# A change to a kernel

A Trainium2 kernel in raw Bass. Each change is traced through the code before it is run; then its result is given, and at the end why.

## The inputs

From the reference program:

~~~python
kernel_name = 'mk_flamingo_gated_d1_seqx_r8_7cd998'
~~~

The reference program's inputs, by name, type and shape:

~~~text
x: float32 [32, 56, 128]
ctx_1024: float32 [32, 1500, 128]
g_xattn: float32 [1]
g_ffn: float32 [1]
L0_xattn_qkv_w: float32 [384, 128]
L0_xattn_qkv_b: float32 [384]
L0_xattn_sa_out_w: float32 [128, 128]
L0_xattn_sa_out_b: float32 [128]
L0_xattn_in_proj_w: float32 [384, 128]
L0_xattn_in_proj_b: float32 [384]
L0_xattn_mha_out_w: float32 [128, 128]
L0_xattn_mha_out_b: float32 [128]
L0_xattn_lin1_w: float32 [512, 128]
L0_xattn_lin1_b: float32 [512]
L0_xattn_lin2_w: float32 [128, 512]
L0_xattn_lin2_b: float32 [128]
L0_xattn_ln1_g: float32 [128]
L0_xattn_ln1_b: float32 [128]
L0_xattn_ln2_g: float32 [128]
L0_xattn_ln2_b: float32 [128]
L0_xattn_ln3_g: float32 [128]
L0_xattn_ln3_b: float32 [128]
L0_ffn_router_w: float32 [4, 128, 4]
L0_ffn_router_b: float32 [4, 4]
L0_ffn_ln_g: float32 [4, 4, 128]
L0_ffn_ln_b: float32 [4, 4, 128]
L0_ffn_w1: float32 [4, 4, 128, 512]
L0_ffn_b1: float32 [4, 4, 512]
L0_ffn_w2: float32 [4, 4, 512, 128]
L0_ffn_b2: float32 [4, 4, 128]
~~~

## The kernel

This version passes the check below. Parts that the changes do not touch are left out, as marked.

~~~python
import concourse.bass as bass
from concourse import mybir
from contextlib import ExitStack
B, NQ, NKEY, C = 32, 56, 1500, 128
HEADS, HD = 8, 16
FF = 512
LAYERS, EXPERTS = 4, 4
TOK = B * NQ
P = 128
TP = PAIR = 2 * NQ
TILES = TOK // TP
KT, KP = 12, 125
QW = HEADS * NQ
NCH = 4
TPS = KT // NCH
SW = TPS * KP
RW = NKEY // TPS
CB = 8
CW = CB * NQ
CHUNKS = TOK // CW
CT = CW // TP
FT = FF // P
MS = 64.0
IS = 1024.0
COLUMNS = 8 + FT + LAYERS * EXPERTS
ROWS = 3 * P + LAYERS * EXPERTS + 2
EPS = 1e-5
WS = 64.0
def flamingo_block(nc, x, ctx_n, ctx_t, squares, columns, per_head, rows, dense, moe_columns, w1, w2, b2, out):
    f32, f16 = mybir.dt.float32, mybir.dt.float16
    ALU, ACT, AX = mybir.AluOpType, mybir.ActivationFunctionType, mybir.AxisListType
    add, sub, mul = ALU.add, ALU.subtract, ALU.mult
    es = ExitStack()
    with es:
        def sb(name, shape, dt=f32):
            return es.enter_context(nc.sbuf_tensor(name, shape, dt))
        def sem(name):
            return es.enter_context(nc.semaphore(name))
# ... lines 39 to 61 left out
        b1_s = moe_columns_s[:, 2 * LAYERS * EXPERTS:].rearrange("p (l k) -> p l k", l=LAYERS)
        rw_hi = sb("rw_hi", [P, LAYERS * EXPERTS], f16)
        rw_lo = sb("rw_lo", [P, LAYERS * EXPERTS], f16)
        rw_sum = sb("rw_sum", [P, LAYERS, EXPERTS])
        m_sa = sb("m_sa", [P, P])
        a_qk = sb("a_qk", [P, HEADS, P])
        a_vo = sb("a_vo", [P, HEADS, P])
        q_bias = sb("q_bias", [P, HEADS])
        x_tm = sb("x_tm", [P, TILES, P])
        y_tm = sb("y_tm", [P, TILES, P])
        z_tm = sb("z_tm", [P, TILES, P])
        f_t = sb("f_t", [P, TOK])
        stats = sb("stats", [P, CT, 6])
        mv = sb("mv", [P, CT, 2])
        ln_var, ln_neg, ln_scale, ln_shift = (sb(n, [P, 3, TILES]) for n in ("ln_var", "ln_neg", "ln_scale", "ln_shift"))
        q_region = sb("q_region", [P, B * QW])
        q_parts = q_region[:, :].bitcast(f16).rearrange("p (b s w) -> p b s w", b=B, s=2)
        ctx_sum = q_region[:, :].rearrange("p (b h n) -> p b h n", b=B, h=HEADS)
        n32 = [v[:].rearrange("p t c -> p (t c)")[:, 0:KT * P] for v in (y_tm, z_tm)]
        t32 = [sb(f"t32_{i}", [P, NKEY]) for i in range(2)]
        n_hi = [sb(f"n_hi{i}", [P, KT, P], f16) for i in range(2)]
        n_lo = [sb(f"n_lo{i}", [P, KT, P], f16) for i in range(2)]
        TPAD = NKEY + 4
        t_hi = [sb(f"t_hi{i}", [P, TPAD], f16) for i in range(2)]
        t_lo = [sb(f"t_lo{i}", [P, TPAD], f16) for i in range(2)]
        p32 = [sb(f"p32_{i}", [P, TPS, QW]) for i in range(2)]
        p_hi = [sb(f"p_hi{i}", [P, TPS, QW], f16) for i in range(2)]
        p_lo = [sb(f"p_lo{i}", [P, TPS, QW], f16) for i in range(2)]
        nmax = sb("nmax", [P, NCH])
        shift_d = [sb(f"shift_d{i}", [P, QW], f16) for i in range(2)]
        p_sum = [sb(f"p_sum{i}", [P, QW]) for i in range(2)]
        inv_sum = sb("inv_sum", [P, NCH])
        inv_parts = sb("inv_parts", [P, 2, NCH], f16)
        inv_diag = sb("inv_diag", [P, 2, QW], f16)
        w1_raw = sb("w1_raw", [P, EXPERTS, FF])
        w2_raw = sb("w2_raw", [P, EXPERTS * FT, P])
        def part(buf, words, dt=f32):
            v = buf[:].rearrange("p a b -> p (a b)") if len(buf.shape) == 3 else buf[:]
            v = v[:, 0:words] if v.dtype is f32 else v[:, 0:2 * words].bitcast(f32)
            return v if dt is f32 else v.bitcast(dt)
        def region(chunk, words, dt=f32, at=0):
            v = q_region[:, chunk * CB * QW + at:chunk * CB * QW + at + words]
            return v if dt is f32 else v.bitcast(dt)
        EW, HW = EXPERTS * FF // 2, FT * CW
        ffh = [region(c, HW).rearrange("p (q n) -> p q n", q=FT) for c in range(CHUNKS)]
        xt_hi, xt_lo = region(0, TOK // 2, f16, HW), region(0, TOK // 2, f16, HW + TOK // 2)
        h32 = [region(1 + i, HW, at=HW).rearrange("p (q n) -> p q n", q=FT) for i in range(2)]
        h_hi = [region(0, HW // 2, f16, i * HW // 2).rearrange("p (q n) -> p q n", q=FT) for i in range(2)]
        h_lo = [region(1, HW // 2, f16, i * HW // 2).rearrange("p (q n) -> p q n", q=FT) for i in range(2)]
        w1_hi = [part(p32[0], EW, f16), region(2, EW, f16)]
        w1_lo = [part(p32[1], EW, f16), region(3, EW, f16)]
        w2_hi = [part(t32[0], EW, f16), region(3, EW, f16, EW)]
        w2_lo = [part(t32[1], EW, f16), region(3, EW, f16, 2 * EW)]
        y_grp, z_grp = (part(p_hi[i], CT * P).rearrange("p (t c) -> p t c", t=CT) for i in (1, 0))
        b2_raw = [part(v, EXPERTS * P) for v in (n_lo[0], n_lo[1], t_lo[0], t_lo[1])]
        b2_parts = [part(v, EXPERTS * P, f16)[:, k * EXPERTS * P:(k + 1) * EXPERTS * P] for v in n_hi for k in range(2)]
        b1_fold = [sb(f"b1_fold{i}", [P, EXPERTS * FT]) for i in range(2)]
        te = [TP, CT, EXPERTS]
        pairs = [TP, CT, EXPERTS, EXPERTS]
        e_stats_s = sb("e_stats_s", [P, CT, 6])
        (m_sum, m_diff, v_sum, e_neg, e_mean, e_var, e_scale, e_shift, gap) = (
            sb(n, [P, CT]) for n in ("m_sum", "m_diff", "v_sum", "e_neg", "e_mean", "e_var", "e_scale", "e_shift", "gap"))
        lg, rank, best, second, picked, halves = (
            sb(n, [P, CT, EXPERTS]) for n in ("lg", "rank", "best", "second", "picked", "halves"))
        e_stds, lg_biases = sb("e_stds", [P, 2, CT]), sb("lg_biases", [P, 2, CT, EXPERTS])
        larger, equal = sb("larger", [P, CT, EXPERTS, EXPERTS]), sb("equal", [P, CT, EXPERTS, EXPERTS])
        lower = sb("lower", [P, EXPERTS, EXPERTS])
        comb_s = sb("comb_s", [P, CHUNKS, CT, EXPERTS])
        psum = es.enter_context(nc.psum_tensor("psum", [P, 8, 512], f32))
        bank = [psum[:, i, :] for i in range(8)]
        max_scores = psum[0:PAIR, 0:TPS, 0:RW]
        x_loaded = [sem(f"x_loaded{c}") for c in range(CHUNKS)]
        fold_loaded, w_loaded, moe_loaded = (sem(n) for n in ("fold_loaded", "w_loaded", "moe_loaded"))
        t_loaded = [sem(f"t_loaded{i}") for i in range(2)]
        n_loaded = [sem(f"n_loaded{i}") for i in range(2)]
        w1_loaded, w2_loaded = sem("w1_loaded"), sem("w2_loaded")
        consts_made, pool_step = sem("consts_made"), sem("pool_step")
        vec_step = sem("vec_step")
        heads_folded = sem("heads_folded")
        folds_mm, folds_done, gates_done, rows_gated = (sem(n) for n in ("folds_mm", "folds_done", "gates_done", "rows_gated"))
        var_ready, scale_ready, normed = ([sem(f"{n}{k}") for k in range(5)] for n in ("var_ready", "scale_ready", "normed"))
        y_tr, y_tr_evac, sa_mm, sa_added, z_tr, z_tr_evac = (sem(n) for n in ("y_tr", "y_tr_evac", "sa_mm", "sa_added", "z_tr", "z_tr_evac"))
        q_mm, q_hi_done, q_lo_done = sem("q_mm"), sem("q_hi_done"), sem("q_lo_done")
        max_mm, max_read, shift_ready = sem("max_mm"), sem("max_read"), sem("shift_ready")
        score_mm, phi_done, plo_done, p_added = sem("score_mm"), sem("phi_done"), sem("plo_done"), sem("p_added")
        pv_mm, ctx_copied, p_sum_mm, inv_ready, inv_diag_ready = (sem(n) for n in ("pv_mm", "ctx_copied", "p_sum_mm", "inv_ready", "inv_diag_ready"))
        inv_mm, sum_done = sem("inv_mm"), sem("sum_done")
        thi_done, tlo_done, nhi_done, nlo_done = sem("thi_done"), sem("tlo_done"), sem("nhi_done"), sem("nlo_done")
        x_biased = sem("x_biased")
        ca_mm, ca_added, ca_back, x2_tr, x2_tr_evac = (sem(n) for n in ("ca_mm", "ca_added", "ca_back", "x2_tr", "x2_tr_evac"))
        ff_back = sem("ff_back")
        ff1_mm, ff1_act, ff2_mm, ff2_added = sem("ff1_mm"), sem("ff1_act"), sem("ff2_mm"), sem("ff2_added")
        w_split, b1_mm, b1_done = sem("w_split"), sem("b1_mm"), sem("b1_done")
        b2_cleared, b2_loaded, b2_ready = sem("b2_cleared"), sem("b2_loaded"), sem("b2_ready")
        hid_mm, gelu_done, hhi_done, hlo_done = sem("hid_mm"), sem("gelu_done"), sem("hhi_done"), sem("hlo_done")
        y_mm, acc_done, y_saved = sem("y_mm"), sem("acc_done"), sem("y_saved")
        e_stats, e_normed, e_step, route_step = (sem(n) for n in ("e_stats", "e_normed", "e_step", "route_step"))
        xt_mm, xthi_done, xtlo_done, logit_mm = (sem(n) for n in ("xt_mm", "xthi_done", "xtlo_done", "logit_mm"))
        lg_ready, gap_ready, gate_tanh, comb_ready = (sem(n) for n in ("lg_ready", "gap_ready", "gate_tanh", "comb_ready"))
        out_ready, out_stored = sem("out_ready"), sem("out_stored")
        fold_loads = [(per_head_s[:], per_head), (squares_s[:], squares), (columns_s[:], columns),
                      (rows_s[:], rows.to_broadcast([P, ROWS]))]
        LN_IN, LN_ONE, LN_TWO, LN_THREE, LN_OUTER = range(5)
        LN_SLOT = (0, 1, 0, 1, 2)
        BR = 32
        def chunk(c):
            return slice(CT * c, CT * (c + 1)) if is_int(c) else bass.ds(c * CT, CT)
        def tiles_of(bank_i):
            return bank[bank_i][0:TP, :].rearrange("p (t c) -> p t c", t=CT)
        def last_count(l, g, e):
            return g * EXPERTS + (CHUNKS * EXPERTS * l + e)
        def expert_groups(engine, body):
            for l in range(LAYERS):
                peeled = 2 if l == LAYERS - 1 else 1
                for g in range(peeled):
                    body(l, g)
                with engine.Fori(peeled, CHUNKS) as g:
                    body(l, g)
        def chained(engine, s, base):
            done = [0]
            def link(ins):
                done[0] += 1
                ins.then_inc(s, 1)
                engine.wait_ge(s, base + done[0])
            return link
        def router_terms(m):
            slot = m % 2 if is_int(m) and m < CHUNKS else 0
            return e_stds[0:TP, slot, :], lg_biases[0:TP, slot, :, :]
        def follower(l, g):
            if is_int(g, 0):
                return CHUNKS * l + CHUNKS - 1, l, CHUNKS - 1
            if l == LAYERS - 1:
                return None
            return g + (CHUNKS * (l + 1) - 1), l + 1, g - 1
        block = es.enter_context(nc.Block())
        def seq_pairs(engine, step):
            step(0, 0)
            step(1, 1)
            with engine.Fori(1, B // 2 - 1) as i:
                for par in range(2):
                    step(i * 2 + par, par)
            step(B - 2, 0)
            step(B - 1, 1)
        def is_int(b, v=None):
            return type(b) is int and (v is None or b == v)
        def before(b, par, j):
            return (b, par, j - 1) if j else (b - 1, 1 - par, NCH - 1)
        ADDS = KT - 1
        def adds(b, j):
            return b * ADDS + (TPS * (j + 1) - 1)
        def context_sums(b):
            return ctx_sum[:, b, :, :] if is_int(b) else ctx_sum[:, bass.ds(b, 1), :, :].rearrange("p o h n -> p (o h) n")
        @block.sync
        def _(sp):
# ... lines 216 to 220 left out
            def load_t(b, par):
                if not is_int(b) or b >= 2:
                    sp.wait_ge(tlo_done, (b - 1) * NCH)
                sp.dma_start(t32[par][:], ctx_t[b] if is_int(b) else ctx_t[bass.ds(b, 1), :, :].rearrange("o p n -> (o p) n")).then_inc(t_loaded[par], 16)
            def load_n(b, par):
                if not is_int(b) or b >= 2:
                    sp.wait_ge(nlo_done, b - 1)
                else:
                    sp.wait_ge(z_tr, CHUNKS)
                sp.dma_start(n32[par][0:KP, :], ctx_n[b] if is_int(b) else ctx_n[bass.ds(b, 1), :, :].rearrange("o p n -> (o p) n")).then_inc(n_loaded[par], 16)
# ... lines 231 to 255 left out
        def _(pool):
            steps = [0]
            def step(ins):
                steps[0] += 1
                ins.then_inc(pool_step, 1)
                pool.wait_ge(pool_step, steps[0])
# ... lines 262 to 272 left out
            for i in range(2):
                nc.gpsimd.memset(t_hi[i][:, NKEY:TPAD], 0.0).then_inc(consts_made, 1)
                nc.gpsimd.memset(t_lo[i][:, NKEY:TPAD], 0.0).then_inc(consts_made, 1)
            T = nc.gpsimd.tensor_tensor
            def scale(k, c):
                at = LN_SLOT[k], slice(CT * c, CT * (c + 1))
                pool.wait_ge(var_ready[k], c + 1)
                step(T(ln_scale[0:TP, *at], ln_var[0:TP, *at], neghalf[0:TP, :], ALU.pow))
                T(ln_shift[0:TP, *at], ln_neg[0:TP, *at], ln_scale[0:TP, *at], mul).then_inc(scale_ready[k], 1)
# ... lines 282 to 288 left out
            def split_piece(l, k):
                s, e = l % 2, k % EXPERTS
                first = k < EXPERTS
                raw = w1_raw[:, e, :] if first else w2_raw[:, e * FT:(e + 1) * FT, :].rearrange("p q c -> p (q c)")
                hi, lo = (w1_hi[s], w1_lo[s]) if first else (w2_hi[s], w2_lo[s])
                cols = slice(e * FF, (e + 1) * FF)
                gain = moe_g_s[:, EXPERTS * l + e:EXPERTS * l + e + 1] if first else 1.0
                nc.gpsimd.tensor_scalar(hi[:, cols], raw, gain, WS, mul, mul)
                step(nc.gpsimd.tensor_scalar(raw, raw, gain, WS, mul, mul))
                last = nc.gpsimd.tensor_tensor(lo[:, cols], raw, hi[:, cols], sub)
                last.then_inc(w_split, 1)
            def split_share(l, g):
                for k in (2 * g, 2 * g + 1):
                    split_piece(l, k)
            def split_ready(l):
                if l == 0:
                    pool.wait_ge(moe_loaded, 16)
                pool.wait_ge(w1_loaded, 16 * (l + 1))
                pool.wait_ge(w2_loaded, 16 * (l + 1))
                pool.wait_ge(b1_mm, l + 1)
                if l == 0:
                    pool.wait_ge(tlo_done, B * NCH)
                elif l == 1:
                    pool.wait_ge(ff2_mm, CHUNKS)
                else:
                    pool.wait_ge(y_mm, CHUNKS * EXPERTS * (l - 1))
            def split_n(b, par):
                pool.wait_ge(nhi_done, b + 1)
                nc.gpsimd.tensor_tensor(n_lo[par][0:KP, :, :].rearrange("p t c -> p (t c)"), n32[par][0:KP, :],
                                        n_hi[par][0:KP, :, :].rearrange("p t c -> p (t c)"), sub).then_inc(nlo_done, 1)
            def sequence(b, par):
                total = p_sum[par][0:KP, :]
                for j in range(NCH):
                    for i in range(TPS):
                        t = TPS * j + i
                        if t == 0:
                            continue
                        pool.wait_ge(phi_done, b * KT + (t + 1))
                        tile = p32[j % 2][0:KP, i, :]
                        if t == 1:
                            if not (is_int(b) and b < 2):
                                pool.wait_ge(p_sum_mm, b - 1)
                            nc.gpsimd.tensor_tensor(total, p32[0][0:KP, 0, :], tile, add).then_inc(p_added, 1)
                        else:
                            pool.wait_ge(p_added, b * ADDS + (t - 1))
                            nc.gpsimd.tensor_tensor(total, total, tile, add).then_inc(p_added, 1)
                    if j == 1 and not is_int(b, B - 1):
                        split_n(b + 1, 1 - par)
                    if is_int(b, B - 1):
                        if j == 0:
                            split_ready(0)
                        for k in ((0,), (1,), (), (2, 3))[j]:
                            split_piece(0, EXPERTS + k)
# ... lines 342 to 346 left out
            TS = nc.gpsimd.tensor_scalar
            E_LINKS = 6
# ... lines 349 to 374 left out
            PIECES = ((0, 1), (2,), (3,), (), ())
# ... lines 376 to 387 left out
            def group(l, g):
                f = follower(l, g)
                if f is None:
                    return
                if l == 0 and g == 0:
                    normalise_e(f[0], f[1], lambda i: y_tm[0:TP, CT * f[2] + i, :])
# ... lines 394 to 406 left out
        def _(act):
            for dst, src in fold_loads:
                act.dma_start(dst, src).then_inc(fold_loaded, 16)
            def normalise(k, c, src, dst):
                act.wait_ge(scale_ready[k], c + 1)
                for i in range(CT):
                    t = CT * c + i
                    last = nc.scalar.activation(dst[0:TP, t, :], src(t, i), ACT.Identity, bias=ln_shift[0:TP, LN_SLOT[k], t:t + 1],
                                                scale=ln_scale[0:TP, LN_SLOT[k], t:t + 1])
                last.then_inc(normed[k], 1)
            def gained(c, bank_i, gain, s):
                a = {} if gain is None else {"scale": gain[:, 0:1], "bias": gain[:, 1:2]}
                nc.scalar.activation(f_t[:, c * CW:(c + 1) * CW], bank[bank_i][:, 0:CW], ACT.Identity, **a).then_inc(s, 1)
            def high_queries(c, h0, h1):
                for h in range(h0, h1):
                    k = c * HEADS + h
                    act.wait_ge(q_mm, k + 1)
                    nc.scalar.activation(q_parts[:, c * CB:(c + 1) * CB, 0, h * NQ:(h + 1) * NQ],
                                         bank[4 + k % 4][:, 0:CW].rearrange("p (b n) -> p b n", b=CB), ACT.Identity,
                                         bias=q_bias[:, h:h + 1]).then_inc(q_hi_done, 1)
            def split_t(b, par, j):
                if j == 0:
                    act.wait_ge(t_loaded[par], 16 * (b // 2 + 1) if is_int(b) else (b - par) * 8 + 16)
                nc.scalar.copy(t_hi[par][:, j * SW:(j + 1) * SW], t32[par][:, j * SW:(j + 1) * SW]).then_inc(thi_done, 1)
            def copy_sums(b):
                act.wait_ge(pv_mm, b * NCH + NCH)
                nc.scalar.copy(context_sums(b), bank[6][:, 0:QW].rearrange("p (h n) -> p h n", h=HEADS)).then_inc(ctx_copied, 1)
            def split_n(b, par):
                act.wait_ge(n_loaded[par], 16 * (b // 2 + 1) if is_int(b) else (b - par) * 8 + 16)
                nc.scalar.copy(n_hi[par][0:KP, :, :].rearrange("p t c -> p (t c)"), n32[par][0:KP, :]).then_inc(nhi_done, 1)
# ... lines 437 to 441 left out
            def heads_out(k, dst, first_bank, factor):
                act.wait_ge(folds_mm, k + 1)
                for i in range(2):
                    last = nc.scalar.activation(dst[:, 4 * i:4 * i + 4, :], bank[first_bank + i][:, :].rearrange("p (h c) -> p h c", h=4),
                                                ACT.Copy, scale=factor)
                last.then_inc(heads_folded, 1)
# ... lines 448 to 469 left out
            def sequence(b, par):
                for j in range(NCH):
                    ring = j % 2
                    if j == 1 and not is_int(b, 0):
                        copy_sums(b - 1)
                    if not (is_int(b, 0) and j < 2):
                        act.wait_ge(pv_mm, b * NCH + (j - 1))
                        act.wait_ge(p_added, adds(b, j - 2) if j >= 2 else adds(b - 1, j + 2))
                    for i in range(TPS):
                        t = TPS * j + i
                        act.wait_ge(score_mm, b * KT + (t + 1))
                        nc.scalar.activation(p32[ring][0:KP, i, :], bank[3 + i][0:KP, 0:QW], ACT.Exp)
                        nc.scalar.activation(p_hi[ring][0:KP, i, :], bank[3 + i][0:KP, 0:QW], ACT.Exp).then_inc(phi_done, 1)
                    if not (is_int(b) and b >= B - 2):
                        split_t(b + 2, par, j)
                    if j == 1 and not is_int(b, B - 1):
                        split_n(b + 1, 1 - par)
            seq_pairs(act, sequence)
            copy_sums(B - 1)
            def split_xt(m, g):
                act.wait_ge(xt_mm, m + 1)
                nc.scalar.copy(xt_hi[:, bass.ds(g * CW, CW)], bank[6][:, 0:CW]).then_inc(xthi_done, 1)
            def gate(m):
                act.wait_ge(gap_ready, m + 1)
                nc.scalar.activation(gap[0:TP], gap[0:TP], ACT.Tanh, scale=0.5).then_inc(gate_tanh, 1)
            def bank_tiles(i_bank):
                return lambda t, i: bank[i_bank][0:TP, i * P:(i + 1) * P]
            for s in range(CHUNKS + 1):
                if s >= 1:
# ... lines 499 to 530 left out
                    act.wait_ge(y_mm, u - 1)
                nc.scalar.copy(h_hi[par], h32[par]).then_inc(hhi_done, 1)
            def group(l, g):
                f = follower(l, g)
                start = l == 0 and is_int(g, 0)
                for e in range(EXPERTS):
                    if e == 3 and f is not None and not start:
                        split_xt(f[0], f[2])
                    unit(l, g, e)
                    if start:
                        if e == 0:
                            normalise(LN_THREE, CHUNKS - 1, bank_tiles(5), z_tm)
                            gate(CHUNKS - 3)
                        if e == 1:
                            split_xt(CHUNKS - 2, CHUNKS - 2)
                            normalise(LN_OUTER, CHUNKS - 1, lambda t, i: x_tm[0:TP, t, :], y_tm)
                        if e == 2:
                            gate(CHUNKS - 2)
                        if e == 3:
                            split_xt(f[0], f[2])
                    if e == 3 and f is not None:
                        gate(f[0])
            expert_groups(act, group)
        @block.vector
        def _(dve):
            steps = [0]
            def step(ins):
                steps[0] += 1
                ins.then_inc(vec_step, 1)
                dve.wait_ge(vec_step, steps[0])
            V = nc.vector
            def variances(k, c, src):
                for i in range(CT):
                    last = V.bn_stats(stats[0:TP, i, :], src(CT * c + i, i))
                step(last)
                for i in range(CT):
                    last = V.bn_aggr(mv[0:TP, i, :], stats[0:TP, i, :])
                step(last)
                at = LN_SLOT[k], slice(CT * c, CT * (c + 1))
                V.tensor_scalar(ln_neg[0:TP, *at], mv[0:TP, :, 0], -1.0, None, mul)
                V.tensor_scalar(ln_var[0:TP, *at], mv[0:TP, :, 1], EPS, None, add).then_inc(var_ready[k], 1)
            for c in range(CHUNKS):
                dve.wait_ge(x_loaded[c], 16)
                variances(LN_IN, c, lambda t, i: x_tm[0:TP, t, :])
            dve.wait_ge(fold_loaded, 16 * len(fold_loads))
            dve.wait_ge(folds_mm, 1)
            V.tensor_tensor(sa_bias, bank[3][:, 128:256], sa_bias, add)
            V.tensor_copy(m_sa[:], bank[3][:, 0:128]).then_inc(folds_done, 1)
            V.tensor_tensor(ca_bias, bank[3][:, 256:257], ca_bias, add)
            V.tensor_copy(rw_sum[:].rearrange("p l e -> p (l e)"), bank[3][:, 260:276])
            V.tensor_scalar(q_bias[:], bank[3][:, 280:288], HD ** -0.5, None, mul)
            step(V.tensor_scalar(rw_s, rw_s, WS, None, mul))
            step(V.tensor_copy(rw_hi[:], rw_s))
            V.tensor_tensor(rw_lo[:], rw_s, rw_hi[:], sub).then_inc(folds_done, 1)
            dve.wait_ge(folds_done, 2)
            def low_queries(c, h0, h1):
                for h in range(h0, h1):
                    k = c * HEADS + h
                    dve.wait_ge(q_hi_done, k + 1)
                    V.scalar_tensor_tensor(out=q_parts[:, c * CB:(c + 1) * CB, 1, h * NQ:(h + 1) * NQ],
                                           in0=bank[4 + k % 4][:, 0:CW].rearrange("p (b n) -> p b n", b=CB), scalar=q_bias[:, h:h + 1],
                                           in1=q_parts[:, c * CB:(c + 1) * CB, 0, h * NQ:(h + 1) * NQ],
                                           op0=add, op1=sub).then_inc(q_lo_done, 1)
            def split_t(b, par, j):
                dve.wait_ge(thi_done, b * NCH + (j + 1))
                V.tensor_tensor(t_lo[par][:, j * SW:(j + 1) * SW], t32[par][:, j * SW:(j + 1) * SW],
                                t_hi[par][:, j * SW:(j + 1) * SW], sub).then_inc(tlo_done, 1)
            def maximum(b, par, j):
                dve.wait_ge(max_mm, b * NCH + (j + 1))
                V.tensor_reduce(out=nmax[0:PAIR, j:j + 1],
                                in_=max_scores, axis=AX.XY, op=ALU.max).then_inc(max_read, 1)
                dve.wait_ge(max_read, b * NCH + (j + 1))
                if j == 0 and not (is_int(b) and b < 2):
                    dve.wait_ge(score_mm, (b - 1) * KT)
                V.tensor_scalar(shift_d[par][0:PAIR, j * PAIR:(j + 1) * PAIR], ident_h[0:PAIR, 0:PAIR],
                                nmax[0:PAIR, j:j + 1], -1.0 / MS, mul, mul).then_inc(shift_ready, 1)
            def fold_b1(l, bank_i):
                dve.wait_ge(b1_mm, l + 1)
                V.tensor_tensor(b1_fold[l % 2][:], bank[bank_i][:, 256:256 + EXPERTS * FT], b1_s[:, l, :], add).then_inc(b1_done, 1)
            dve.wait_ge(consts_made, 8)
            for s in range(CHUNKS + 2):
                if s < CHUNKS:
                    dve.wait_ge(normed[LN_IN], s + 1)
                    step(V.tensor_tensor(z_tm[0:TP, chunk(s), :], y_tm[0:TP, chunk(s), :],
                                         sa_bias[0:TP, None, :].to_broadcast([TP, CT, P]), add))
                if s >= 2:
                    low_queries(s - 2, 0, HEADS // 2)
                if s < CHUNKS:
                    dve.wait_ge(sa_mm, s + 1)
                    V.tensor_tensor(z_tm[0:TP, chunk(s), :], tiles_of(1), z_tm[0:TP, chunk(s), :], add).then_inc(sa_added, 1)
                    dve.wait_ge(sa_added, s + 1)
                if s == CHUNKS + 1:
                    maximum(0, 0, 0)
                if s >= 2:
                    low_queries(s - 2, HEADS // 2, HEADS)
                if s == CHUNKS + 1:
                    maximum(0, 0, 1)
                if s < CHUNKS:
                    variances(LN_ONE, s, lambda t, i: z_tm[0:TP, t, :])
                if s < 2:
                    for j in range(NCH):
                        split_t(s, s, j)
                if s == 1:
                    dve.wait_ge(gates_done, 1)
                    V.tensor_scalar(g3_row, g3_row, gates[:, 0:1], None, mul)
                    V.tensor_scalar(b3_row, b3_row, gates[:, 0:1], None, mul).then_inc(rows_gated, 1)
            def low_probs(b, j):
                ring = j % 2
                dve.wait_ge(phi_done, b * KT + TPS * (j + 1))
                V.tensor_tensor(p_lo[ring][0:KP, :, :].rearrange("p t w -> p (t w)"),
                                p32[ring][0:KP, :, :].rearrange("p t w -> p (t w)"),
                                p_hi[ring][0:KP, :, :].rearrange("p t w -> p (t w)"), sub).then_inc(plo_done, 1)
            def invert(b):
                dve.wait_ge(p_sum_mm, b + 1)
                link = chained(dve, inv_ready, b * 4)
                link(V.reciprocal(inv_sum[0:PAIR, :], bank[7][0:PAIR, QW:QW + NCH]))
                link(V.tensor_scalar(inv_sum[0:PAIR, :], inv_sum[0:PAIR, :], IS, None, mul))
                link(V.tensor_scalar(inv_parts[0:PAIR, 0, :], inv_sum[0:PAIR, :], 1.0, None, mul))
                link(V.tensor_tensor(inv_parts[0:PAIR, 1, :], inv_sum[0:PAIR, :], inv_parts[0:PAIR, 0, :], sub))
                blocks = [PAIR, 2 * NCH, PAIR]
                V.tensor_tensor(inv_diag[0:PAIR, :, :].rearrange("p s (j w) -> p (s j) w", j=NCH),
                                ident_h[0:PAIR, None, 0:PAIR].to_broadcast(blocks),
                                inv_parts[0:PAIR, :, :].rearrange("p s j -> p (s j)")[:, :, None].to_broadcast(blocks),
                                mul).then_inc(inv_diag_ready, 1)
            def divide(b):
                dve.wait_ge(inv_mm, b + 1)
                dve.wait_ge(ctx_copied, b + 1)
                o = context_sums(b)
                V.scalar_tensor_tensor(out=o, in0=bank[7][:, 0:QW].rearrange("p (h n) -> p h n", h=HEADS), scalar=1.0 / IS, in1=o,
                                       op0=mul, op1=mul).then_inc(sum_done, 1)
            maximum(0, 0, 2)
            fold_b1(0, 3)
            maximum(0, 0, 3)
            def sequence(b, par):
                for j in range(NCH):
                    first = is_int(b, 0) and j == 0
                    pb, ppar, pj = before(b, par, j)
                    if not first:
                        low_probs(pb, pj)
                    if not is_int(b, B - 1):
                        maximum(b + 1, 1 - par, j)
                    if not first and not (is_int(pb) and pb >= B - 2):
                        split_t(pb + 2, ppar, pj)
                    if not is_int(b, 0):
                        if j == 1:
                            invert(b - 1)
                        if j == 3:
                            divide(b - 1)
            seq_pairs(dve, sequence)
            low_probs(B - 1, NCH - 1)
            invert(B - 1)
            divide(B - 1)
            def to_residual(c, bank_i, bias, s):
                V.scalar_tensor_tensor(out=f_t[:, c * CW:(c + 1) * CW], in0=bank[bank_i][:, 0:CW], scalar=bias[:, 0:1],
                                       in1=f_t[:, c * CW:(c + 1) * CW], op0=add, op1=add).then_inc(s, 1)
            def bank_tiles(i_bank):
                return lambda t, i: bank[i_bank][0:TP, i * P:(i + 1) * P]
            def outer_residual(c):
                dve.wait_ge(normed[LN_THREE], c + 1)
                z, xc = z_tm[0:TP, chunk(c), :], x_tm[0:TP, chunk(c), :]
                step(V.tensor_tensor(z, z, g3_row[0:TP, None, :].to_broadcast([TP, CT, P]), mul))
                if c == 0:
                    dve.wait_ge(x_biased, 1)
                step(V.tensor_tensor(xc, xc, z, add))
                variances(LN_OUTER, c, lambda t, i: x_tm[0:TP, t, :])
            def e_statistics(m, src):
                if not is_int(m, 0):
                    dve.wait_ge(e_normed, m)
                for i in range(CT):
                    last = V.bn_stats(e_stats_s[0:TP, i, :], src(i))
                last.then_inc(e_stats, 1)
            def split_xt(m, g):
                dve.wait_ge(xthi_done, m + 1)
                V.tensor_tensor(xt_lo[:, bass.ds(g * CW, CW)], bank[6][:, 0:CW], xt_hi[:, bass.ds(g * CW, CW)], sub).then_inc(xtlo_done, 1)
            RANK_LINKS, WEIGH_LINKS = 9, 2
            a = slice(0, TP)
            def rank_experts(m):
                link = chained(dve, route_step, m * (RANK_LINKS + WEIGH_LINKS))
                e_std, lg_bias = router_terms(m)
                dve.wait_ge(logit_mm, m + 1)
                link(V.scalar_tensor_tensor(out=lg[a], in0=bank[7][a, 0:CT * EXPERTS].rearrange("p (t e) -> p t e", t=CT),
                                            scalar=1.0 / WS, in1=e_std[:, :, None].to_broadcast(te), op0=mul, op1=mul))
                last = V.tensor_tensor(lg[a], lg[a], lg_bias, add)
                last.then_inc(lg_ready, 1)
                dve.wait_ge(lg_ready, m + 1)
                other, own = lg[a, :, None, :].to_broadcast(pairs), lg[a, :, :, None].to_broadcast(pairs)
                V.tensor_tensor(larger[a], other, own, ALU.is_gt)
                link(V.tensor_tensor(equal[a], other, own, ALU.is_equal))
                link(V.tensor_tensor(equal[a], equal[a], lower[a, None, :, :].to_broadcast(pairs), mul))
                link(V.tensor_tensor(larger[a], larger[a], equal[a], add))
                link(V.tensor_reduce(out=rank[a], in_=larger[a], axis=AX.X, op=add))
                V.tensor_scalar(best[a], rank[a], 0.0, None, ALU.is_equal)
                link(V.tensor_scalar(second[a], rank[a], 1.0, None, ALU.is_equal))
                V.tensor_tensor(picked[a], best[a], second[a], add)
                link(V.tensor_tensor(best[a], best[a], second[a], sub))
                link(V.tensor_tensor(halves[a], best[a], lg[a], mul))
                link(V.tensor_tensor(halves[a, :, 0:2], halves[a, :, 0:2], halves[a, :, 2:4], add))
                V.tensor_tensor(gap[a], halves[a, :, 0], halves[a, :, 1], add).then_inc(gap_ready, 1)
            def weigh_experts(m, g):
                link = chained(dve, route_step, m * (RANK_LINKS + WEIGH_LINKS) + RANK_LINKS)
                dve.wait_ge(gate_tanh, m + 1)
                link(V.tensor_tensor(best[a], best[a], gap[a, :, None].to_broadcast(te), mul))
                link(V.tensor_tensor(best[a], best[a], picked[a], add))
                d = comb_s[a, g, :, :] if is_int(g) else comb_s[a, bass.ds(g, 1), :, :].rearrange("p o t e -> p (o t) e")
                V.tensor_scalar(d, best[a], 0.5 / WS, None, mul).then_inc(comb_ready, 1)
            def output_bias(l):
                if l == 0:
                    dve.wait_ge(b2_loaded, 16 * 2 * LAYERS)
                rows = slice(0, BR + 1)
                step(V.tensor_scalar(b2_raw[l][rows, :], b2_raw[l][rows, :], WS, None, mul))
                step(V.tensor_copy(b2_parts[l][rows, :], b2_raw[l][rows, :]))
                V.tensor_tensor(b2_parts[l][BR:BR + 1, :], b2_raw[l][BR:BR + 1, :], b2_parts[l][BR:BR + 1, :], sub).then_inc(b2_ready, 1)
            def dense_residual(c):
                dve.wait_ge(ff2_mm, c + 1)
                to_residual(c, 2, l2b_s, ff2_added)
                dve.wait_ge(ff_back, c + 1)
                variances(LN_THREE, c, bank_tiles(5))
# ... lines 748 to 771 left out
            def low_parts(l, g, e):
                u, par = last_count(l, g, e), e % 2
                dve.wait_ge(hhi_done, u + 1)
                V.tensor_tensor(h_lo[par], h32[par], h_hi[par], sub).then_inc(hlo_done, 1)
# ... lines 776 to 794 left out
            def finish(g):
                V.scalar_tensor_tensor(out=x_tm[0:TP, chunk(g), :], in0=y_grp[0:TP],
                                       scalar=gates[0:TP, 1:2], in1=x_tm[0:TP, chunk(g), :], op0=mul, op1=add).then_inc(out_ready, 1)
            def group(l, g):
                f = follower(l, g)
                start = l == 0 and is_int(g, 0)
                for e in range(EXPERTS):
                    if is_int(g, 0) and 0 < l < LAYERS - 1 and e == 3:
                        fold_b1(l + 1, 7)
                    if start and e == 2:
                        rank_experts(CHUNKS - 2)
                    if e == 3 and f is not None and not start:
                        rank_experts(f[0])
                    low_parts(l, g, e)
                    if start and e == 0:
                        outer_residual(CHUNKS - 1)
                        weigh_experts(CHUNKS - 3, CHUNKS - 3)
                    if start and e == 1:
                        split_xt(CHUNKS - 2, CHUNKS - 2)
                    if e == 2 and f is not None and not start or e == 3 and start:
                        split_xt(f[0], f[2])
                    if e:
                        accumulate(l, g, e - 1)
                    elif not start:
                        accumulate(l - 1 if is_int(g, 0) else l, CHUNKS - 1 if is_int(g, 0) else g - 1, EXPERTS - 1)
                        if f is None:
                            finish(g - 1)
                        else:
                            e_statistics(f[0], lambda i: y_grp[0:TP, i, :])
                    if start and e == 1:
                        fold_b1(1, 7)
                        dve.wait_ge(normed[LN_OUTER], CHUNKS)
                        e_statistics(CHUNKS - 1, lambda i: y_tm[0:TP, CT * (CHUNKS - 1) + i, :])
                    if start and e == 2:
                        weigh_experts(CHUNKS - 2, CHUNKS - 2)
                    if start and e == 3:
                        rank_experts(f[0])
                    if e == 3 and f is not None:
                        weigh_experts(f[0], f[2])
            expert_groups(dve, group)
            accumulate(LAYERS - 1, CHUNKS - 1, EXPERTS - 1)
            finish(CHUNKS - 1)
        @block.tensor
        def _(pe):
            def mm(dst, lhs, rhs, start=True, stop=True):
                return nc.tensor.matmul(dst, lhs, rhs, start=start, stop=stop)
            pe.wait_ge(fold_loaded, 16 * len(fold_loads))
            pe.wait_ge(consts_made, 8)
            mm(bank[3][:, 0:128], sa_wv_s, sa_wot_s)
            mm(bank[3][:, 128:256], sa_bv_s[:, 0:1].to_broadcast([P, P]), sa_wot_s)
            mm(bank[3][:, 256:257], wot_s, bv_s[:])
            mm(bank[3][:, 260:276], ones32[:], rw_s)
            for h in range(HEADS):
                last = mm(bank[3][:, 280 + h:281 + h], wk_s[:, h, :], bq_s[:, h:h + 1])
            last.then_inc(folds_mm, 1)
            def fold_heads(first_bank, a, b):
                for h in range(HEADS):
                    last = mm(bank[first_bank + h // 4][:, (h % 4) * P:(h % 4 + 1) * P], a[:, h, :], b[:, h, :])
                last.then_inc(folds_mm, 1)
            def to_features(c, src, bank_i, s):
                for i in range(CT):
                    last = nc.tensor.transpose(bank[bank_i][:, i * TP:(i + 1) * TP], src[0:TP, CT * c + i, :], ident[0:TP, 0:TP])
                last.then_inc(s, 1)
            def to_tokens(c, bank_i, s):
                for i in range(CT):
                    t = CT * c + i
                    last = nc.tensor.transpose(bank[bank_i][0:TP, i * P:(i + 1) * P], f_t[:, t * TP:(t + 1) * TP], ident[:])
                last.then_inc(s, 1)
            def fold_queries(c, h0, h1):
                for h in range(h0, h1):
                    k = c * HEADS + h
                    if k >= 4:
                        pe.wait_ge(q_lo_done, k - 3)
                    mm(bank[4 + k % 4][:, 0:CW], a_qk[:, h, :], f_t[:, c * CW:(c + 1) * CW]).then_inc(q_mm, 1)
            def queries(b, s, w0, w):
                if is_int(b):
                    return q_parts[:, b, s, w0:w0 + w]
                return q_parts[:, bass.ds(b, 1), s, w0:w0 + w].rearrange("p o w -> p (o w)")
            def maximum(b, par, j):
                if j == 0:
                    pe.wait_ge(thi_done, (b + 1) * NCH)
                if not (is_int(b, 0) and j == 0):
                    pe.wait_ge(max_read, b * NCH + j)
                for r in range(TPS):
                    last = mm(psum[0:PAIR, r, 0:RW], queries(b, 0, j * PAIR, PAIR), t_hi[par][:, r * RW:(r + 1) * RW])
                last.then_inc(max_mm, 1)
            def fold_b1(l, bank_i, k0=0, k1=EXPERTS * FT):
                if k0 == 0:
                    pe.wait_ge(w1_loaded, 16 * (l + 1))
                    if l == 0:
                        pe.wait_ge(moe_loaded, 16)
                for k in range(k0, k1):
                    e, q = divmod(k, FT)
                    last = mm(bank[bank_i][:, 256 + k:257 + k], w1_raw[:, e, q * P:(q + 1) * P],
                              moe_b_s[:, EXPERTS * l + e:EXPERTS * l + e + 1])
                if k1 == EXPERTS * FT:
                    last.then_inc(b1_mm, 1)
            for s in range(CHUNKS + 2):
                if s < CHUNKS:
                    pe.wait_ge(normed[LN_IN], s + 1)
                    if s:
                        pe.wait_ge(y_tr_evac, s)
                    to_features(s, y_tm, 0, y_tr)
                if s == 0:
                    fold_heads(4, wq_s, wk_s)
                    pe.wait_ge(folds_done, 1)
                if s == 1:
                    fold_heads(6, wv_s, wo_s)
                if s >= 2:
                    if s == 2:
                        pe.wait_ge(heads_folded, 2)
                    pe.wait_ge(z_tr_evac, s - 1)
                    fold_queries(s - 2, 0, HEADS // 2)
                if s < CHUNKS:
                    pe.wait_ge(y_tr_evac, s + 1)
                    if s:
                        pe.wait_ge(sa_added, s)
                    for i in range(CT):
                        t = CT * s + i
                        last = mm(bank[1][0:TP, i * P:(i + 1) * P], f_t[:, t * TP:(t + 1) * TP], m_sa[:])
                    last.then_inc(sa_mm, 1)
                if s == CHUNKS + 1:
                    pe.wait_ge(z_tr_evac, CHUNKS)
                    maximum(0, 0, 0)
                if s >= 2:
                    fold_queries(s - 2, HEADS // 2, HEADS)
                if s == CHUNKS + 1:
                    maximum(0, 0, 1)
                if 1 <= s <= CHUNKS:
                    pe.wait_ge(normed[LN_ONE], s)
                    if s > 1:
                        pe.wait_ge(z_tr_evac, s - 1)
                    to_features(s - 1, z_tm, 2, z_tr)
            maximum(0, 0, 2)
            fold_b1(0, 3)
            maximum(0, 0, 3)
            pe.wait_ge(q_lo_done, CHUNKS * HEADS)
            pe.wait_ge(b1_done, 1)
            def scores(b, par, j):
                if j == 0:
                    pe.wait_ge(tlo_done, (b + 1) * NCH)
                    pe.wait_ge(shift_ready, (b + 1) * NCH)
                for i in range(TPS):
                    t = TPS * j + i
                    dst = bank[3 + i][:, 0:QW]
                    keys = slice(t * KP, t * KP + P)
                    if not (is_int(b, 0) and j == 0):
                        pe.wait_ge(phi_done, b * KT + (t - TPS + 1))
                    mm(dst, t_hi[par][:, keys], queries(b, 0, 0, QW), True, False)
                    mm(dst, t_hi[par][:, keys], queries(b, 1, 0, QW), False, False)
                    mm(dst, t_lo[par][:, keys], queries(b, 0, 0, QW), False, False)
                    mm(dst, scale_h[0:PAIR, :], shift_d[par][0:PAIR, :], False, True).then_inc(score_mm, 1)
            def weighted(b, par, j):
                ring = j % 2
                pe.wait_ge(plo_done, b * NCH + (j + 1))
                if j == 0:
                    pe.wait_ge(nlo_done, b + 1)
                    if not is_int(b, 0):
                        pe.wait_ge(ctx_copied, b)
                for i in range(TPS):
                    t = TPS * j + i
                    hi, lo = p_hi[ring][0:KP, i, :], p_lo[ring][0:KP, i, :]
                    first, end = t == 0, t == KT - 1
                    mm(bank[6][:, 0:QW], n_hi[par][0:KP, t, :], hi, first, False)
                    mm(bank[6][:, 0:QW], n_hi[par][0:KP, t, :], lo, False, False)
                    last = mm(bank[6][:, 0:QW], n_lo[par][0:KP, t, :], hi, False, end)
                last.then_inc(pv_mm, 1)
            def probability_sums(b, par):
                pe.wait_ge(p_added, b * ADDS + ADDS)
                if not (is_int(b) and b < 1):
                    pe.wait_ge(sum_done, b)
                for j in range(NCH):
                    last = mm(bank[7][0:PAIR, QW + j:QW + j + 1], p_sum[par][0:KP, j * PAIR:(j + 1) * PAIR], ones32[0:KP, 0:1])
                last.then_inc(p_sum_mm, 1)
            def spread_inverses(b):
                pe.wait_ge(inv_diag_ready, b + 1)
                mm(bank[7][:, 0:QW], ones_w[0:PAIR, :], inv_diag[0:PAIR, 0, :], True, False)
                mm(bank[7][:, 0:QW], ones_w[0:PAIR, :], inv_diag[0:PAIR, 1, :], False, True).then_inc(inv_mm, 1)
            def sequence(b, par):
                for j in range(NCH):
                    if not is_int(b, B - 1):
                        maximum(b + 1, 1 - par, j)
                    if j == 2 and not is_int(b, 0):
                        spread_inverses(b - 1)
                    scores(b, par, j)
                    if not (is_int(b, 0) and j == 0):
                        weighted(*before(b, par, j))
                    if j == 0 and not is_int(b, 0):
                        probability_sums(b - 1, 1 - par)
            seq_pairs(pe, sequence)
            def project(c, h0, h1):
                if h0 == 0:
                    pe.wait_ge(sum_done, (c + 1) * CB)
                    if c:
                        pe.wait_ge(ca_added, c)
                for h in range(h0, h1):
                    last = mm(bank[0][:, 0:CW], a_vo[:, h, :], ctx_sum[:, c * CB:(c + 1) * CB, h, :], h == 0, h == HEADS - 1)
                if h1 == HEADS:
                    last.then_inc(ca_mm, 1)
            pe.wait_ge(max_read, B * NCH)
            project(0, 0, HEADS // 2)
            weighted(B - 1, 1, NCH - 1)
            probability_sums(B - 1, 1)
            project(0, HEADS // 2, HEADS)
            spread_inverses(B - 1)
            def transposes_e(m, g):
                pe.wait_ge(e_normed, m + 1)
                if not is_int(m, 0):
                    pe.wait_ge(xtlo_done, m)
                for i in range(CT):
                    last = nc.tensor.transpose(bank[6][:, i * TP:(i + 1) * TP], z_grp[0:TP, i, :], ident[0:TP, 0:TP])
                last.then_inc(xt_mm, 1)
            def logits(m, l, g):
                pe.wait_ge(xtlo_done, m + 1)
                if not is_int(m, 0):
                    pe.wait_ge(lg_ready, m)
                cols = slice(EXPERTS * l, EXPERTS * (l + 1))
                for i in range(CT):
                    dst = bank[7][0:TP, i * EXPERTS:(i + 1) * EXPERTS]
                    hi, lo = (v[:, bass.ds(g * CW + i * TP, TP)] for v in (xt_hi, xt_lo))
                    mm(dst, hi, rw_hi[:, cols], True, False)
                    mm(dst, hi, rw_lo[:, cols], False, False)
                    last = mm(dst, lo, rw_hi[:, cols], False, True)
                last.then_inc(logit_mm, 1)
# ... lines 1019 to 1054 left out
            def hidden(l, g, e):
                u, s = last_count(l, g, e), l % 2
                if is_int(g, 0):
                    pe.wait_ge(w_split, 2 * EXPERTS * l + (e + 1 if l else EXPERTS + e + 1))
                toks = bass.ds(g * CW, CW)
                for q in range(FT):
                    if not (is_int(u, 0)):
                        pe.wait_ge(gelu_done, u * FT + (q - FT + 1))
                    dst, w = bank[q][:, 0:CW], slice(e * FF + q * P, e * FF + (q + 1) * P)
                    mm(dst, w1_hi[s][:, w], xt_hi[:, toks], True, False)
                    mm(dst, w1_hi[s][:, w], xt_lo[:, toks], False, False)
                    mm(dst, w1_lo[s][:, w], xt_hi[:, toks], False, True).then_inc(hid_mm, 1)
# ... lines 1067 to 1083 left out
            def group(l, g):
                f = follower(l, g)
                start = l == 0 and is_int(g, 0)
                for e in range(EXPERTS):
# ... lines 1088 to 1110 left out
                    if is_int(g, 0) and l < LAYERS - 1 and e in B1_PARTS[l > 0]:
                        if e == 0:
                            pe.wait_ge(lg_ready, CHUNKS * l + CHUNKS - 1 if l else CHUNKS - 2)
                        fold_b1(l + 1, 7, *B1_PARTS[l > 0][e])
            expert_groups(pe, group)
            output(LAYERS - 1, CHUNKS - 1, EXPERTS - 1)
_OUT = (B, NQ, C)
def kernel(**inputs):
# ... lines 1119 to 1126 left out
    def heads_first(w):
        return w.reshape(HEADS, HD, P).transpose(1, 0, 2)
    layout = {
        "x": a["x"].reshape(TOK, C),
# ... lines 1131 to 1153 left out
    for name, v in layout.items():
        v = _np.ascontiguousarray(v)
        arrays[f"in_{name}"] = v
        args.append(nc.dram_tensor(f"in_{name}", v.shape, _mybir.dt.from_np(v.dtype), kind="ExternalInput").ap())
    args.append(nc.dram_tensor("out", (TOK, C), _mybir.dt.float32, kind="ExternalOutput").ap())
    flamingo_block(nc, *args)
    r = _run(nc, [arrays], core_ids=[0])
    return _np.asarray(r.results[0]["out"]).reshape(_OUT)
~~~

## The check

Each version is built for the chip and then run in the instruction-level simulator with its race detector on. The run must end, and the outputs must be finite and agree with the reference within bounds. A version can fail by a data race, a semaphore race, a deadlock, NaN or inf, wrong values, a read of memory that it has not written, or a refusal by the build. The simulator fills memory that was never written with NaN and refuses most reads of bytes that still belong to an earlier tile.

## Change 1, to the kernel above

~~~diff
--- before.py
+++ after.py
@@ -129,7 +129,9 @@
         comb_s = sb("comb_s", [P, CHUNKS, CT, EXPERTS])
         psum = es.enter_context(nc.psum_tensor("psum", [P, 8, 512], f32))
         bank = [psum[:, i, :] for i in range(8)]
-        max_scores = psum[0:PAIR, 0:TPS, 0:RW]
+        def max_scores(b, j):
+            k = TPS * (j % 2) if is_int(b, 0) else 0
+            return psum[0:PAIR, k:k + TPS, 0:RW]
         x_loaded = [sem(f"x_loaded{c}") for c in range(CHUNKS)]
         fold_loaded, w_loaded, moe_loaded = (sem(n) for n in ("fold_loaded", "w_loaded", "moe_loaded"))
         t_loaded = [sem(f"t_loaded{i}") for i in range(2)]
@@ -598,7 +600,7 @@
             def maximum(b, par, j):
                 dve.wait_ge(max_mm, b * NCH + (j + 1))
                 V.tensor_reduce(out=nmax[0:PAIR, j:j + 1],
-                                in_=max_scores, axis=AX.XY, op=ALU.max).then_inc(max_read, 1)
+                                in_=max_scores(b, j), axis=AX.XY, op=ALU.max).then_inc(max_read, 1)
                 dve.wait_ge(max_read, b * NCH + (j + 1))
                 if j == 0 and not (is_int(b) and b < 2):
                     dve.wait_ge(score_mm, (b - 1) * KT)
@@ -659,8 +661,8 @@
                 V.scalar_tensor_tensor(out=o, in0=bank[7][:, 0:QW].rearrange("p (h n) -> p h n", h=HEADS), scalar=1.0 / IS, in1=o,
                                        op0=mul, op1=mul).then_inc(sum_done, 1)
             maximum(0, 0, 2)
-            fold_b1(0, 3)
             maximum(0, 0, 3)
+            fold_b1(0, 6)
             def sequence(b, par):
                 for j in range(NCH):
                     first = is_int(b, 0) and j == 0
@@ -873,10 +875,13 @@
             def maximum(b, par, j):
                 if j == 0:
                     pe.wait_ge(thi_done, (b + 1) * NCH)
-                if not (is_int(b, 0) and j == 0):
+                if is_int(b, 0):
+                    if j >= 2:
+                        pe.wait_ge(max_read, j - 1)
+                else:
                     pe.wait_ge(max_read, b * NCH + j)
                 for r in range(TPS):
-                    last = mm(psum[0:PAIR, r, 0:RW], queries(b, 0, j * PAIR, PAIR), t_hi[par][:, r * RW:(r + 1) * RW])
+                    last = mm(max_scores(b, j)[:, r, :], queries(b, 0, j * PAIR, PAIR), t_hi[par][:, r * RW:(r + 1) * RW])
                 last.then_inc(max_mm, 1)
             def fold_b1(l, bank_i, k0=0, k1=EXPERTS * FT):
                 if k0 == 0:
@@ -918,17 +923,15 @@
                     maximum(0, 0, 0)
                 if s >= 2:
                     fold_queries(s - 2, HEADS // 2, HEADS)
-                if s == CHUNKS + 1:
-                    maximum(0, 0, 1)
                 if 1 <= s <= CHUNKS:
                     pe.wait_ge(normed[LN_ONE], s)
                     if s > 1:
                         pe.wait_ge(z_tr_evac, s - 1)
                     to_features(s - 1, z_tm, 2, z_tr)
-            maximum(0, 0, 2)
-            fold_b1(0, 3)
-            maximum(0, 0, 3)
             pe.wait_ge(q_lo_done, CHUNKS * HEADS)
+            for j, part in ((1, (0, 5)), (2, (5, 10)), (3, (10, 16))):
+                maximum(0, 0, j)
+                fold_b1(0, 6, *part)
             pe.wait_ge(b1_done, 1)
             def scores(b, par, j):
                 if j == 0:
~~~

### Trace

1. The diff, hunk by hunk.
 - `max_scores` becomes a function: for b = 0 and odd j it gives banks 3..5, otherwise banks 0..2, columns 0:500 (RW = 1500/3), 112 partitions.
 - DVE `maximum`: `in_=max_scores(b, j)`.
 - DVE prologue: `fold_b1(0, 3)` after max 2 becomes `fold_b1(0, 6)` after max 3.
 - PE `maximum`: for b = 0 it waits `max_read >= j - 1` only when j >= 2; otherwise `b * NCH + j` as before. The destination is `max_scores(b, j)[:, r, :]`.
 - PE prologue: `maximum(0, 0, 1)` leaves the s = 5 pass. `q_lo_done >= 32` moves ahead of it. Maxima 1, 2, 3 alternate with pieces (0,5), (5,10), (10,16) of `fold_b1` in bank 6, then `b1_done`.

2. Names and shapes. `is_int` is defined later in `flamingo_block`, but `max_scores` is first called inside the engine blocks, after that definition. For a `Fori` index, `is_int(b, 0)` is False, so k = 0. `[:, r, :]` on a [112, 3, 500] view gives [112, 500] in one bank, 2000 bytes, under the 2 KiB that the Trainium skill's PSUM page allows a matmul. The DVE read is one PSUM input over three banks, as before. The loop variable `part` in the PE function shadows the outer `part`; no printed PE line calls that helper. Legal.

3. Which banks are live before max 1? CHUNKS = 1792/448 = 4, so the loop has s = 0..5. At s = 5, PE runs `fold_queries(3, 0, 4)`, waits `z_tr_evac >= 4`, runs max 0 into banks 0..2, then `fold_queries(3, 4, 8)` with k = 28..31 in banks 4, 5, 6, 7. Max 1 now overwrites banks 3, 4, 5. Banks 4 and 5 are read by ACT (`high_queries`) and DVE (`low_queries`). DVE waits `q_hi_done >= k + 1` before each low read, and `q_lo_done` reaches 32 only after k = 31. PE's `pe.wait_ge(q_lo_done, CHUNKS * HEADS)` now stands before max 1, so both readers have finished with banks 4..7. The `heads_out` reads of banks 4..7 lie behind `heads_folded >= 2`, waited at s = 2.

4. Is bank 3 still being read? Its early readers are the DVE lines up to `q_bias` from `bank[3][:, 280:288]`. They come before DVE's `step(...)` waits and `dve.wait_ge(folds_done, 2)`, and so before every `q_lo_done` increment. DVE is a strict FIFO by the Trainium skill's TensorE page, and `q_lo_done >= 32` on PE follows all of it. The old code already wrote this bank in `fold_b1(0, 3)` at about this point. ACT lines 448 to 469 are left out and not judged; the printed ACT reads of bank 3 wait on `score_mm`.

5. Max 0 to max 3 by hand. Max 0: banks 0..2, no `max_read` wait; its earlier readers are closed by `z_tr_evac >= 4` and, for bank 1, `sa_added` 4, which precedes `normed[LN_ONE]` 4 that PE waited for at s = 4. Max 1: banks 3..5, no wait, disjoint from the max 0 read. Max 2: banks 0..2, waits `max_read >= 1`, which DVE's reduce of max 0 raises. Max 3: banks 3..5, waits `max_read >= 2`, the reduce of max 1. Each reuse waits for exactly the prior reader of those banks.

6. Does DVE read the matching banks? It waits `max_mm >= j + 1` and reads `max_scores(0, j)`, with the same parity. `max_mm` rises once per maximum, on the last matmul; the TensorE page says matmuls complete in program order, so a count of 2 means max 1 is complete even if PE runs ahead. PE can be at most one maximum further. `max_read` has a single incrementing engine, DVE, and each increment is waited for there. No second producer can meet these waits.

7. `fold_b1` in bank 6. Columns 256..271 are written by `start=True` one-column matmuls in three pieces: k = 0..4, 5..9, 10..15. The waits for `w1_loaded` and `moe_loaded` run at k0 = 0; the increment of `b1_mm` at k1 = 16 happens once. Each column is its own complete group, so clearing the bank's bits destroys no open sum. The earlier bank 6 reader is k = 30, behind `q_lo_done >= 32`. The DVE reader waits `b1_mm >= 1` and now names bank 6, so both sides agree. During its reads PE may write banks 0..2, but not bank 6: `weighted` first runs in sequence(0) at j = 1, behind `pe.wait_ge(b1_done, 1)`.

8. Handover to the main loop. `sequence(0, 0)` at j = 0 starts with `maximum(1, 1, 0)`: `is_int(1, 0)` is False, so it waits `max_read >= 4` and writes banks 0..2. That covers max 2 in those banks. Then `scores(0, 0, 0)` writes banks 3..5 with no `phi_done` wait. Could the max 3 read still be active there? `max_read >= 4` has already passed on PE, and `shift_ready >= 4` follows as well. Both the max 1 and the max 3 reads are finished. Each score chain opens with `start=True` over 128 partitions, so bits left by the maxima are cleared.

9. Middle and last trips: for b >= 1 the waits are `b * NCH + j` and banks 0..2, as before. For b = 31, max_read reaches 128, and `pe.wait_ge(max_read, B * NCH)` is untouched.

10. Could the new order hang? PE: queries, q_lo_done 32, max 1, w1 wait, fold piece, max 2, max 3, b1_done. DVE: max 0, low_queries to 32, max 1, split and variance work of earlier s already done, max 2, max 3, fold_b1. The wait for `q_lo_done` 32 needs DVE past max 0, whose `max_mm` 1 is issued earlier by PE. DVE's max 1 needs only PE's max 1. Then b1_mm follows max 3 and DVE reaches it after max 3. No cycle. The w1 wait is now before max 2 instead of after it. The sync lines that issue that load are left out; the printed `load_t` and `load_n` waits depend on `tlo_done`, `nlo_done`, `z_tr`, whose first counts are reachable without max 2. Nothing printed makes it depend on shift 2.

11. Removed waits: the b = 0 waits for j = 1 (`max_read >= 1`) and one fewer for j = 2, 3. Step 5 covers them, since the banks alternate. The `b1_fold[0]` write precedes its gelu use by the whole main loop. Pool's `b1_mm >= 1` wait in `split_ready(0)` is still met.

12. Weighing. No fault remains from the printed lines. The riskiest new access is max 1 writing banks 3..5 just after the last query folds; the moved wait for `q_lo_done >= 32` closes it, and `max_read >= 4` in `maximum(1, 1, 0)` closes the later reuse by the scores. The forecast is that the version passes, with residual doubt on the unprinted ACT and sync lines.

Verdict before the run: it passes the check (chance of passing: 91 in 100).

### Result

The version passed the check.

## Why change 1 passed

A near version failed with a data race:

~~~text
PsumBankConflict: PSUM bank conflict (core 0): PE WRITE(psum) and the earlier Activation READ(psum) both use PSUM bank 4, partitions 0-31, and nothing orders them: the earlier instruction is Activation instruction #86 and engine PE is only synchronized with Activation instructions through #85.
Prior Instruction I-1270 : ACT Activation wait:S[q_mm]>=29 out=[dt.float16@q_region_set+21728:[[28672, 128], [896, 8], [1, 56]]] in=[dt.float32@psum_set+2048:[[4096, 128], [1, 448]], dt.float32@q_bias_set+4:[[8, 128], [1, 1]], 1, 0] func=ActivationFunctionType.Identity  update:S[q_hi_done]++1
[cut]
~~~

From that version to this one:

~~~diff
--- before.py
+++ after.py
@@ -662,6 +662,6 @@
                                        op0=mul, op1=mul).then_inc(sum_done, 1)
             maximum(0, 0, 2)
+            maximum(0, 0, 3)
             fold_b1(0, 6)
-            maximum(0, 0, 3)
             def sequence(b, par):
                 for j in range(NCH):
@@ -924,6 +924,4 @@
                 if s >= 2:
                     fold_queries(s - 2, HEADS // 2, HEADS)
-                if s == CHUNKS + 1:
-                    maximum(0, 0, 1)
                 if 1 <= s <= CHUNKS:
                     pe.wait_ge(normed[LN_ONE], s)
@@ -931,8 +929,8 @@
                         pe.wait_ge(z_tr_evac, s - 1)
                     to_features(s - 1, z_tm, 2, z_tr)
-            maximum(0, 0, 2)
-            fold_b1(0, 6)
-            maximum(0, 0, 3)
             pe.wait_ge(q_lo_done, CHUNKS * HEADS)
+            for j, part in ((1, (0, 5)), (2, (5, 10)), (3, (10, 16))):
+                maximum(0, 0, j)
+                fold_b1(0, 6, *part)
             pe.wait_ge(b1_done, 1)
             def scores(b, par, j):
~~~

The easiest place to break was max 1. For b = 0 and odd j, `max_scores` now names banks 3, 4 and 5, and `fold_queries(3, HEADS // 2, HEADS)` has just left k = 28..31 in banks 4, 5, 6 and 7. ACT's `high_queries` and DVE's `low_queries` still have to read them. PE's last wait inside those folds, at k = 31, is `q_lo_done` >= 28, which covers readers only through k = 27.

`pe.wait_ge(q_lo_done, CHUNKS * HEADS)` waits for 32. DVE waits `q_hi_done` >= k + 1 before each low read, so the count of 32 puts both engines' reads before max 1.

The near version issued `maximum(0, 0, 1)` ahead of that wait. Its message names ACT instruction #86, waiting on `q_mm` >= 29 and reading bank 4, which is k = 28; PE was synchronized only through #85, which fits the `q_lo_done` >= 28 wait that covers readers through k = 27. In the earlier passing kernel max 1 wrote banks 0 to 2, so the late wait did no harm.

The rule that decides the case comes from the message and the PSUM page: two engines on one bank and quadrant must be ordered. On a chip the overlap would raise `PSUM_COLLISION` and could corrupt the reads; not run there.

The other reuses of the maxima's banks, by max 2, max 3, `maximum(1, 1, 0)` and the first scores, hold through `max_read` >= 1 and >= 2 in the prologue, and >= 4 in `maximum(1, 1, 0)`.

The trace in hindsight. The forecast was right. Step 3 decided it: "`pe.wait_ge(q_lo_done, CHUNKS * HEADS)` now stands before max 1", exactly the order that the near version lacked.

Step 7 is false where it says "During its reads PE may write banks 0..2": after the third piece PE stops at `pe.wait_ge(b1_done, 1)`, which that DVE read itself raises, so PE writes no bank during it.

Steps 4 and 10 leaned on left-out ACT and sync lines and said so; the pass settles both doubts for the simulator, with no race and no hang there.

To carry over. When a PSUM write is moved to other banks, list the last readers of each new bank on every engine, and compare the highest count the writing engine has waited for with the count those readers raise.
